# A change to a kernel

A Trainium2 kernel in raw Bass. Each change is traced through the code before it is run; then its result is given, and at the end why.

## The inputs

From the reference program:

~~~python
kernel_name = 'mk_cond_resid_d4_seqx_r4_54a409'
~~~

The reference program's inputs, by name, type and shape:

~~~text
x: float32 [32, 64, 1024]
itok_B_1_7: int32 [32]
itok_B_6_15: int32 [32]
itok_B_3_7: int32 [32]
itok_B_0_15: int32 [32]
L0_cond_weight: float32 [1024, 1024]
L0_cond_bias: float32 [1024]
L0_cond_lora_a_weights: float32 [8, 16, 1024]
L0_cond_lora_b_weights: float32 [8, 1024, 16]
L0_cond_scaling_factors: float32 [8]
L1_cond_base_weight: float32 [1024, 1024]
L1_cond_base_bias: float32 [1024]
L1_cond_lora_A_w: float32 [32, 16, 1024]
L1_cond_lora_B_w: float32 [32, 1024, 16]
L2_cond_weight: float32 [8, 1024, 1024]
L3_cond_weights: float32 [16, 64, 64]
~~~

## The kernel

This version passes the check below. Parts that the changes do not touch are left out, as marked.

~~~python
from contextlib import ExitStack
import concourse.bass as bass
from concourse import mybir
F32 = mybir.dt.float32
F32R = mybir.dt.float32r
I32 = mybir.dt.int32
ALU = mybir.AluOpType
AX = mybir.AxisListType
P = 128
BATCHES, ROWS, FEATS = 32, 64, 1024
PAIRS = BATCHES // 2
KT = FEATS // P
HK = KT // 2
RANK = 16
# ... lines 15 to 20 left out
LOW = 2 * RANK
KL = GROUPS * LOW
# ... lines 23 to 56 left out
def build(nc, xt, ids_cols, ids2_row, w0, a1_cols, wt, b0_col, b1_row, scale, a_tab, b_tab, w3, out):
    ctx = ExitStack()
    with ctx:
# ... lines 60 to 69 left out
        wm = sb("wm", [P, KT, 2, FEATS], F32R)
# ... lines 71 to 73 left out
        low_split = [sb(f"low_split{n}", [KL, P], F32R) for n in range(2)]
# ... lines 75 to 77 left out
        b1_split = side[0:KL, 1, :]
# ... lines 79 to 81 left out
        xs = ops[:, at:at + 2 * FEATS].rearrange("p (k s r) -> p k s r", s=2, r=P)
# ... lines 83 to 90 left out
        b0_split = ops[:, at:at + FEATS + RANK]
        ones_r = low_split[0]
        arena = sb("arena", [P, ARENA], F32)
        bias = sb("bias", [P, FEATS], F32)
# ... lines 95 to 107 left out
        acc_a = arena[:, AT_ACC_A:AT_ACC_A + N1_COLS]
        d_row = arena[0:1, AT_ACC_A:AT_ACC_A + N1_COLS]
        w_stage = arena[:, 0:WAITING * FEATS].rearrange("p (t n) -> p t n", n=FEATS)
        b0_stage = arena[:, AT_B:AT_B + FEATS + RANK]
        b1_stage = arena[:, AT_B:AT_B + FEATS + 1]
        x_buf = arena[:, AT_X:AT_X + FEATS].rearrange("p (b k r) -> p b k r", b=2, r=ROWS)
        x2 = arena[:, AT_X2:AT_X2 + FEATS]
        out_rows = arena[:, AT_OUT:AT_OUT + FEATS]
        b0_rows = out_rows
        def evicted(n):
            home = bias[:, :] if n % EVICTIONS < 2 else out_rows
            return home[:, (n % 2) * BANK:(n % 2 + 1) * BANK]
        d_col = sb("d_col", [KL, 1], F32)
        B = BATCHES
        ids_i = sb("ids_i", [B, 4], I32)
        ids2_i = sb("ids2_i", [B, B], I32)
        ids2 = sb("ids2", [B, B + 1], F32)
        num_col = sb("num_col", [B, 1], F32)
        num_row = sb("num_row", [B, SLOTS], F32)
        odd = sb("odd", [B, B + 1], I32)
        keys = sb("keys", [B, B + 1], F32)
        ones = sb("ones", [B, B], F32)
        same = sb("same", [B, B], F32)
        less = sb("less", [B, B], F32)
        more = sb("more", [B, B], F32)
        counts = sb("counts", [B, 4], F32)
        one_hot = sb("one_hot", [B, SLOTS], F32)
        rank_hot = sb("rank_hot", [B, MATS2 + 1], F32)
        facts = sb("facts", [B, 6], F32)
        table = sb("table", [1, T_ALL], I32)
        y_ps = psum("y_ps", [P, FEATS])
        y2_ps = psum("y2_ps", [P, FEATS])
# ... lines 140 to 145 stand in the diff
        PASS2 = (y2_ps, t_ps, y_ps)
        SPLIT = ((0, 0), (0, 1), (1, 0))
        ids_in, b0_in, b1_in, scale_in = sem("ids_in"), sem("b0_in"), sem("b1_in"), sem("scale_in")
        slot_in = [sem(f"slot_in{n}") for n in range(STAGES)]
        iota_ready, zeros_ready, ident_zero, ident_ready, acc_zero = (
            sem("iota_ready"), sem("zeros_ready"), sem("ident_zero"), sem("ident_ready"), sem("acc_zero"))
        ones_ready = sem("ones_ready")
        a1_in = [sem(f"a1_in{n}") for n in range(STAGES)]
        w0_folded, w0_hi, w0_lo = sem("w0_folded"), sem("w0_hi"), sem("w0_lo")
        a1_hi, b0_hi, b0_lo = sem("a1_hi"), sem("b0_hi"), sem("b0_lo")
        w1_folded, w1_hi, w1_lo = sem("w1_folded"), sem("w1_hi"), sem("w1_lo")
        acc_a_step, acc_w_step, acc_hi, acc_lo = (
            sem("acc_a_step"), sem("acc_w_step"), sem("acc_hi"), sem("acc_lo"))
        product_done, evictions, w1_used = sem("product_done"), sem("evictions"), sem("w1_used")
        a1_stored = [sem(f"a1_stored{n}") for n in range(EVICTIONS)]
        g_stored, b0_stored, d_stored = sem("g_stored"), sem("b0_stored"), sem("d_stored")
        b0_ready, m_hi, m_lo = sem("b0_ready"), sem("m_hi"), sem("m_lo")
        bias_done, bias_ready = sem("bias_done"), sem("bias_ready")
        order_step, order_mm = sem("order_step"), sem("order_mm")
        batches_ready, loras_ready, table_ready = sem("batches_ready"), sem("loras_ready"), sem("table_ready")
        mask_step, plan_step, plan_ready = sem("mask_step"), sem("plan_step"), sem("plan_ready")
        x_in, a_in, b_in, w3_in = sem("x_in"), sem("a_in"), sem("b_in"), sem("w3_in")
        w_in = [sem(f"w_in{n}") for n in range(WAITING)]
        stored = sem("stored")
        w_folded, w_hi, w_lo = sem("w_folded"), sem("w_hi"), sem("w_lo")
        w3_folded, w3_hi_ready, w3_lo_ready = sem("w3_folded"), sem("w3_hi_ready"), sem("w3_lo_ready")
        x_hi_ready, x_lo_ready = sem("x_hi_ready"), sem("x_lo_ready")
        a_hi_ready, a_lo_ready = sem("a_hi_ready"), sem("a_lo_ready")
        b_hi, b_again, b_lo, g_ready = sem("b_hi"), sem("b_again"), sem("b_lo"), sem("g_ready")
        low_done, low_step, low_ready = sem("low_done"), sem("low_step"), sem("low_ready")
        main_half = sem("main_half")
        y_done, x2_ready = sem("y_done"), sem("x2_ready")
# ... lines 178 to 181 left out
        first_copied, first_taken, second_copied = sem("first_copied"), sem("first_taken"), sem("second_copied")
# ... lines 183 to 187 left out
        def second_of(eng, j):
            return entry(eng, j + T_SECOND, MATS2 - 1)
# ... lines 190 to 194 left out
        def _(sp):
# ... lines 196 to 222 left out
            def load_chunk(matrix, rank, k):
                if k >= WAITING:
                    sp.wait_ge(w_lo, rank * KT + (k - WAITING + 1))
                elif not (isinstance(rank, int) and rank == 0):
# ... lines 227 to 291 left out
            def x_and_a(j):
                sp.wait_ge(x_lo_ready, 2 * j)
# ... lines 294 to 305 left out
            def behind_layer2(j):
                second, following = second_of(sp, j), next_of(sp, j)
# ... lines 308 to 316 left out
            def step(j):
                b_rows(j + 1)
                store(j - 2)
                layer3_of(j + 1)
                x_and_a(j + 2)
                after_next(j - 2)
                behind_layer2(j - 1)
# ... lines 324 to 333 left out
            with sp.Fori(2, PAIRS - 2) as j:
                step(j)
# ... lines 336 to 345 left out
            second = second_of(sp, PAIRS - 1)
# ... lines 347 to 349 left out
            for n, cols in enumerate(BANKS):
                sp.wait_ge(out_ready, PAIRS + n)
                for b in range(2):
                    sp.dma_start(out[batches[b]][:, cols], out_rows[b * ROWS:(b + 1) * ROWS, cols]).then_inc(stored, 16)
            sp.wait_ge(stored, 16 + 32 * (PAIRS - 1) + 32 * NB)
        @block.gpsimd
        def _(pool):
# ... lines 357 to 371 left out
            for k in range(KT):
                pool.wait_ge(slot_in[k % STAGES], 16 * (k // STAGES + 1))
                diag = slot(k)[:, k * P:(k + 1) * P]
                nc.gpsimd.tensor_tensor(diag, diag, ident[:, :], ALU.add).then_inc(w0_folded, 1)
            for k in range(KT):
                pool.wait_ge(slot_in[k % STAGES], 16 * KT // STAGES + 16 * (k // STAGES + 1))
                diag = slot(k)[:, k * P:(k + 1) * P]
                nc.gpsimd.tensor_tensor(diag, diag, ident[:, :], ALU.add).then_inc(w1_folded, 1)
            def fold(rank, tiles):
                for k in tiles:
                    pool.wait_ge(w_in[place(k)], rank * landed(k) + 16 * (k // WAITING + 1))
                    diag = w_stage[:, place(k), k * P:(k + 1) * P]
                    nc.gpsimd.tensor_tensor(diag, diag, ident[:, :], ALU.add).then_inc(w_folded, 1)
            def fold_w3(j):
                pool.wait_ge(w3_in, 32 * j + 32)
                nc.gpsimd.tensor_tensor(w3_stage[:, :], w3_stage[:, :], ident[:, :], ALU.add).then_inc(w3_folded, 1)
# ... lines 388 to 390 left out
            with pool.Fori(0, PAIRS - 1) as j:
                fold_w3(j + 1)
                second, following = second_of(pool, j), next_of(pool, j)
# ... lines 394 to 397 left out
            second = second_of(pool, PAIRS - 1)
# ... lines 399 to 402 left out
        def xs_of(h, part):
            return xs[:, h * HK:(h + 1) * HK, part, :].rearrange("p k (b r) -> p k b r", b=2)
# ... lines 405 to 411 left out
        def t_lo_of(h):
            return x2[:, BANKS[h]].rearrange("p (k b r) -> p k b r", b=2, r=ROWS)
        def a_of(layer):
            return a_stage[:, layer]
        def a_split_of(layer, part):
            cols = slice((2 * layer + part) * LOW, (2 * layer + part + 1) * LOW)
            return a_split[:, :, cols].rearrange("p k (b r) -> p b k r", b=2)
        def w0_blocks(k, part):
            return wm[:, :, part, k * P:(k + 1) * P]
        @block.scalar
        def _(act):
# ... lines 423 to 446 left out
            nc.scalar.mul(b0_rows, y_ps[:, :], scale_sb[:, 0:1]).then_inc(b0_ready, 1)
            def take_m(i):
                act.wait_ge(product_done, DONE_M + i + 1)
                nc.scalar.copy(wm[:, i, 0, :], PASS2[i % 3][:, :]).then_inc(m_hi, 1)
            def take_bias():
                act.wait_ge(bias_done, 1)
                act.wait_ge(g_stored, 16)
                nc.scalar.copy(bias[:, :], low_ps[:, :, :].rearrange("p n c -> p (n c)")).then_inc(bias_ready, 1)
# ... lines 455 to 458 left out
            def x_hi(j, h):
                if not (isinstance(j, int) and j == 0):
# ... lines 461 to 463 left out
            def a_hi(j):
                if not (isinstance(j, int) and j == 0):
# ... lines 466 to 470 left out
            def b_hi_part(j, layer):
                if not (isinstance(j, int) and j == 0):
                    act.wait_ge(y_done, j)
                act.wait_ge(b_in, 128 * j + 128)
                split, stage = ((b0_split, b0_stage), (b1_split, b1_stage[:, 0:FEATS]))[layer]
# ... lines 476 to 479 left out
            def b_again_parts(layer):
                split, stage = ((b0_split, b0_stage), (b1_split, b1_stage[:, 0:FEATS]))[layer]
# ... lines 482 to 499 left out
            def xs2_hi(j, h, second):
                def parts(by_batch):
                    act.wait_ge(t_done, 2 * j + (h + 1))
                    if not (isinstance(j, int) and j == 0):
# ... lines 504 to 510 left out
            def x2_hi(j):
                act.wait_ge(x2_ready, j + 1)
                if not (isinstance(j, int) and j == 0):
                    act.wait_ge(t_done, 2 * j)
                nc.scalar.copy(x2_split[:, 0, :], x2).then_inc(x2_hi_ready, 1)
            def split_w3(j):
                act.wait_ge(w3_folded, j + 1)
                if not (isinstance(j, int) and j == 0):
                    act.wait_ge(t_done, 2 * j)
                nc.scalar.copy(w3_split[:, 0, :], w3_stage[:, :]).then_inc(w3_hi_ready, 1)
            def take_out(j):
                second = second_of(act, j)
                with act.If(second != 0):
                    act.wait_ge(l2_done, j + 1)
                    nc.scalar.copy(out_rows[BY_SECOND, :], y2_ps[ROWS:P, :]).then_inc(second_copied, 1)
                with act.Else():
# ... lines 527 to 529 left out
                    nc.scalar.copy(out_rows, y2_ps[:, :]).then_inc(out_ready, 1)
            def take_last_out(j):
                second = second_of(act, j)
                act.wait_ge(stored, 32 * j + 16)
                with act.If(second != 0):
                    convert_second(second, j, range(KT))
                    copy_first(j)
                    for n, cols in enumerate(BANKS):
                        act.wait_ge(l2_done, j + (1 + n))
                        nc.scalar.copy(out_rows[BY_SECOND, cols], y2_ps[ROWS:P, cols]).then_inc(second_copied, 1)
                with act.Else():
                    for n, cols in enumerate(BANKS):
                        act.wait_ge(l2_done, j + (1 + n))
                        nc.scalar.copy(out_rows[:, cols], y_ps[:, cols]).then_inc(out_ready, 1)
            def copy_first(j):
                act.wait_ge(tile_used, KT * j + KT)
                nc.scalar.copy(out_rows[BY_FIRST, :], y_ps[0:ROWS, :]).then_inc(first_copied, 1)
# ... lines 547 to 550 left out
            def behind_layer2(j, second, its_second, last=False):
# ... lines 552 to 557 left out
                xs2_hi(j + 1, 0, its_second)
# ... lines 559 to 564 left out
                with act.Else():
                    act.sem_inc(first_copied, 1)
                    act.sem_inc(first_taken, 1)
# ... lines 568 to 570 left out
            def first_step():
                act.wait_ge(product_done, DONE_M + KT)
                a_hi(1)
                split_w3(0)
                convert_first((6,))
                x_hi(1, 0)
                convert_first((7,))
                x_hi(1, 1)
                b_hi_part(1, 0)
                b_again_parts(0)
                x2_hi(0)
                b_hi_part(1, 1)
                b_again_parts(1)
            def second_step():
                a_hi(2)
                x_hi(2, 0)
                second, its_second = second_of(act, 0), second_of(act, 1)
                xs2_hi(0, 0, second)
                xs2_hi(0, 1, second)
                x_hi(2, 1)
                split_w3(1)
                x2_hi(1)
                behind_layer2(0, second, its_second)
                for layer in range(2):
                    b_again_parts(layer)
            def step(j, last=False):
                before, second, its_second = next_of(act, j - 2), second_of(act, j - 1), second_of(act, j)
                take_out(j - 2)
                xs2_hi(j - 1, 1, second)
                second_half_of(before, j - 2, SECOND_HALF[:1])
                if not last:
                    a_hi(j + 1)
                split_w3(j)
                second_half_of(before, j - 2, SECOND_HALF[1:2])
                if not last:
                    x_hi(j + 1, 0)
                second_half_of(before, j - 2, SECOND_HALF[2:])
                if not last:
                    x_hi(j + 1, 1)
                x2_hi(j)
                behind_layer2(j - 1, second, its_second, last)
                if not last:
                    for layer in range(2):
                        b_again_parts(layer)
# ... lines 615 to 632 left out
            first_step()
            second_step()
            with act.Fori(2, PAIRS - 1) as j:
                step(j)
            step(PAIRS - 1, last=True)
            j = PAIRS
            take_out(j - 2)
            xs2_hi(j - 1, 1, second_of(act, j - 1))
# ... lines 641 to 643 left out
        def _(dve):
# ... lines 645 to 654 left out
            def masks():
# ... lines 656 to 666 left out
                nc.vector.tensor_scalar(ones_r[:, :], low_mask[:, :], 0.0, 1.0, ALU.mult, ALU.add).then_inc(ones_ready, 1)
# ... lines 668 to 680 left out
            def order_the_batches():
# ... lines 682 to 688 left out
                then(nc.vector.tensor_reduce(counts[:, 0:1], less[:, :], AX.X, ALU.add))
                settled()
                then(nc.vector.tensor_tensor(keys[:, :], odd[:, :], ids2[:, :], ALU.add))
# ... lines 692 to 694 left out
                then(nc.vector.tensor_reduce(counts[:, 1:2], less[:, :], AX.X, ALU.add))
# ... lines 696 to 703 left out
            def rank_the_matrices():
# ... lines 705 to 708 left out
                then(nc.vector.tensor_scalar(counts[:, 1:2], id2, 1.0, counts[:, 3:4], ALU.add, ALU.mult))
# ... lines 710 to 714 left out
            def plan_layer2():
                def slots(first, n=PAIRS):
                    return table[:, T_RANK + first:T_RANK + first + 2 * n].rearrange("o (j s) -> o s j", s=2)[:, 0, :]
                mine, its_second, of_next = slots(0), slots(1, PAIRS), slots(2, PAIRS)
# ... lines 719 to 722 left out
                nc.vector.tensor_tensor(second, its_second, mine, ALU.subtract).then_inc(plan_step, 1)
                nc.vector.tensor_tensor(following, of_next, its_second, ALU.subtract).then_inc(plan_step, 1)
                dve.wait_ge(plan_step, 2)
                nc.vector.tensor_tensor(second, second, its_second, ALU.mult)
                nc.vector.tensor_tensor(following, following, of_next, ALU.mult).then_inc(plan_ready, 1)
            def split_slot(k):
# ... lines 729 to 740 left out
                else:
                    dve.wait_ge(acc_a_step, k)
                    nc.vector.scalar_tensor_tensor(out=acc_a, in0=a1_fp32, scalar=b0_sb[:, k:k + 1], in1=acc_a,
                                                   op0=ALU.mult, op1=ALU.add).then_inc(acc_a_step, 1)
            def split_w1(k):
# ... lines 746 to 752 left out
                nc.vector.scalar_tensor_tensor(out=acc_w, in0=slot(k)[:, 0:FEATS], scalar=b0_sb[:, k:k + 1], in1=acc_w,
                                               op0=ALU.mult, op1=ALU.add).then_inc(acc_w_step, 1)
# ... lines 755 to 759 left out
            def take_m(i):
                dve.wait_ge(m_hi, i + 1)
                nc.vector.tensor_tensor(wm[:, i, 1, :], PASS2[i % 3][:, :], wm[:, i, 0, :], ALU.subtract).then_inc(m_lo, 1)
            def x_lo(j, h):
                dve.wait_ge(x_hi_ready, 2 * j + (h + 1))
                nc.vector.tensor_tensor(xs_of(h, 1), x_of(h), xs_of(h, 0), ALU.subtract).then_inc(x_lo_ready, 1)
# ... lines 766 to 770 left out
            def b_lo_part(j, layer):
                split, stage = ((b0_split, b0_stage), (b1_split, b1_stage[:, 0:FEATS]))[layer]
                hi = group(layer, HI)
                dve.wait_ge(b_hi, 2 * j + (1 + layer))
                if layer == 1:
                    nc.vector.tensor_copy(d_col[hi, :], b1_stage[hi, FEATS:])
                nc.vector.tensor_tensor(split[group(layer, B_LO), :], stage[hi, :], split[hi, :],
                                        ALU.subtract).then_inc(b_lo, 1)
            def b_lo_parts(j):
                for layer in range(2):
                    b_lo_part(j, layer)
            def couple(j):
                dve.wait_ge(b_lo, 2 * j + 1)
                dve.wait_ge(b_again, 2 * j + 1)
                if not (isinstance(j, int) and j == 0):
                    dve.wait_ge(low_done, 2 * j)
                nc.vector.tensor_tensor(g_split[:, group(1, HI)].rearrange("p (b r) -> p b r", b=2),
                                        g_mask[:, :].rearrange("p (b r) -> p b r", b=2),
                                        b0_split[:, FEATS:].unsqueeze(1).to_broadcast([KL, 2, RANK]),
                                        ALU.mult).then_inc(g_ready, 1)
            def sum_low(j, layer):
# ... lines 792 to 797 left out
                if layer == 0:
                    nc.vector.tensor_tensor(total, by_hi, mask, ALU.mult).then_inc(low_step, 1)
                else:
                    dve.wait_ge(b_lo, 2 * j + 2)
                    nc.vector.scalar_tensor_tensor(out=total, in0=by_hi, scalar=d_col[rows, 0:1], in1=mask,
                                                   op0=ALU.add, op1=ALU.mult).then_inc(low_step, 1)
                dve.wait_ge(low_step, 9 * j + (4 * layer + 2))
                nc.vector.tensor_tensor(total, total, part, ALU.add).then_inc(low_step, 1)
            def split_low(j, layer):
                hi, a_lo = group(layer, HI), group(layer, A_LO)
                rows = slice(hi.start, a_lo.stop)
                total, split = low_sum[rows, :], low_split[layer]
                dve.wait_ge(low_step, 9 * j + (4 * layer + 3 + layer))
                if not (isinstance(j, int) and j == 0):
                    dve.wait_ge(y_done, j)
                nc.vector.tensor_copy(split[rows, :], total).then_inc(low_step, 1)
                nc.vector.tensor_copy(split[group(layer, B_LO), :], low_sum[hi, :])
                dve.wait_ge(low_step, 9 * j + (4 * layer + 4 + layer))
                nc.vector.tensor_tensor(split[group(layer, LOW_LO), :], low_sum[hi, :], split[hi, :],
                                        ALU.subtract).then_inc(low_ready, 1)
            def finish_low(j):
                rows = slice(group(1, HI).start, group(1, A_LO).stop)
                dve.wait_ge(low_done, 2 * j + 2)
                dve.wait_ge(low_step, 9 * j + 7)
                nc.vector.tensor_tensor(low_sum[rows, :], low_ps[rows, 1, 0:P], low_sum[rows, :], ALU.add).then_inc(low_step, 1)
                split_low(j, 1)
            def convert(rank, tiles):
                for k in tiles:
                    dve.wait_ge(w_hi, rank * KT + (k + 1))
                    nc.vector.tensor_tensor(ring[:, k, 1, :], w_stage[:, place(k), :], ring[:, k, 0, :],
                                            ALU.subtract).then_inc(w_lo, 1)
            def take_x2(j):
# ... lines 830 to 836 stand in the diff
                    dve.wait_ge(t_lo_ready, at)
                    nc.vector.tensor_tensor(t_lo_of(h), t_lo_of(h), xs2_of(h, 0, by_batch), ALU.subtract).then_inc(t_lo_left, 1)
                    dve.wait_ge(t_lo_left, at)
                    nc.vector.tensor_tensor(xs2_of(h, 1, by_batch), t_of(0), t_lo_of(h), ALU.add).then_inc(xs2_lo_ready, 1)
                with dve.If(second != 0):
                    left_and_summed(True)
                with dve.Else():
                    left_and_summed(False)
            def x2_lo(j):
                dve.wait_ge(x2_hi_ready, j + 1)
                nc.vector.tensor_tensor(x2_split[:, 1, :], x2, x2_split[:, 0, :], ALU.subtract).then_inc(x2_lo_ready, 1)
            def split_w3(j):
                dve.wait_ge(w3_hi_ready, j + 1)
                nc.vector.tensor_tensor(w3_split[:, 1, :], w3_stage[:, :], w3_split[:, 0, :], ALU.subtract).then_inc(w3_lo_ready, 1)
            def second_half_of(rank, tiles):
                with dve.If(rank != 0):
                    convert(rank, tiles)
            def add_first(j):
                dve.wait_ge(first_copied, j + 1)
                nc.vector.tensor_tensor(out_rows[BY_FIRST, :], y_ps[ROWS:P, :], out_rows[BY_FIRST, :],
                                        ALU.add).then_inc(first_taken, 1)
            def take_out(j):
                second = second_of(dve, j)
                with dve.If(second != 0):
                    dve.wait_ge(second_copied, j + 1)
                    nc.vector.tensor_tensor(out_rows[BY_SECOND, :], y2_ps[0:ROWS, :], out_rows[BY_SECOND, :],
                                            ALU.add).then_inc(out_ready, 1)
            def take_last_out(j):
                second = second_of(dve, j)
                with dve.If(second != 0):
                    convert(second, range(KT))
                    add_first(j)
                    for n, cols in enumerate(BANKS):
                        dve.wait_ge(second_copied, j + (1 + n))
                        nc.vector.tensor_tensor(out_rows[BY_SECOND, cols], y2_ps[0:ROWS, cols], out_rows[BY_SECOND, cols],
                                                ALU.add).then_inc(out_ready, 1)
            def behind_layer2(j, second, its_second, last=False):
                following = next_of(dve, j)
                with dve.If(second != 0):
                    convert(second, FIRST_HALF)
                with dve.Else():
                    if not last:
                        b_lo_parts(j + 2)
                xs2_lo(j + 1, 0, its_second)
                with dve.If(second != 0):
                    convert(second, SECOND_HALF)
                    add_first(j)
                    if not last:
                        b_lo_parts(j + 2)
                with dve.If(following != 0):
                    convert(following, FIRST_HALF)
            def first_step():
                sum_low(0, 0)
                split_low(0, 0)
                sum_low(0, 1)
                finish_low(0)
                a_lo(1)
                split_w3(0)
                convert(0, (6,))
                x_lo(1, 0)
# ... lines 897 to 915 stand in the diff
                take_x2(1)
                x2_lo(1)
                behind_layer2(0, second, its_second)
            def step(j, last=False):
                before, second, its_second = next_of(dve, j - 2), second_of(dve, j - 1), second_of(dve, j)
                take_out(j - 2)
                sum_low(j, 0)
                split_low(j, 0)
                couple(j)
                sum_low(j, 1)
                xs2_lo(j - 1, 1, second)
                second_half_of(before, SECOND_HALF[:1])
                finish_low(j)
                if not last:
                    a_lo(j + 1)
                split_w3(j)
                second_half_of(before, SECOND_HALF[1:2])
                if not last:
                    x_lo(j + 1, 0)
                second_half_of(before, SECOND_HALF[2:])
                take_x2(j)
                if not last:
                    x_lo(j + 1, 1)
                x2_lo(j)
                behind_layer2(j - 1, second, its_second, last)
            masks()
            for k in range(KT):
                split_slot(k)
            start_the_order()
            for k in range(KT):
                split_w1(k)
            split_accs()
# ... lines 948 to 954 left out
            for h in range(2):
                x_lo(0, h)
# ... lines 957 to 966 left out
            first_step()
            second_step()
            with dve.Fori(2, PAIRS - 1) as j:
                step(j)
            step(PAIRS - 1, last=True)
            j = PAIRS
            xs2_lo(j - 1, 1, second_of(dve, j - 1))
# ... lines 974 to 977 left out
        def _(pe):
            def warm_up():
                for n in range(WARM_UPS):
                    nc.tensor.matmul(y_ps[:, 0:P], ident[:, :], ident[:, :], start=True, stop=True)
# ... lines 982 to 1005 left out
            def a1_products():
                for k in range(KT):
                    pe.wait_ge(w0_hi, k + 1)
                    for i in range(KT):
                        nc.tensor.matmul(PASS1[i], wm[:, i, 0, k * P:(k + 1) * P], a1[:, k, 0, :], start=k == 0, stop=False)
                    pe.wait_ge(w0_lo, k + 1)
                    for i in range(KT):
                        for part_w, part_a in SPLIT[1:]:
                            op = nc.tensor.matmul(PASS1[i], wm[:, i, part_w, k * P:(k + 1) * P], a1[:, k, part_a, :],
                                                  start=False, stop=k == KT - 1 and part_w == 1)
                        if k == KT - 1:
                            op.then_inc(product_done, 1)
            def g_products():
                pe.wait_ge(evictions, 1)
                pe.wait_ge(b0_lo, KT)
                for k in range(KT):
                    for part_w, part_a in SPLIT:
                        op = nc.tensor.matmul(PASS1[0], b0_side[:, part_w, k, :], a1[:, k, part_a, :],
                                              start=k == 0 and part_w == part_a, stop=k == KT - 1 and part_w == 1)
                op.then_inc(product_done, 1)
            def by_w1(to, left, last=False):
                for k in range(KT):
                    pe.wait_ge(w1_lo, k + 1)
                    for part_w, part_r in SPLIT:
                        for cols in BANKS:
                            op = nc.tensor.matmul(to[:, cols], left(part_w, k), ring[:, k, part_r, cols],
                                                  start=k == 0 and part_w == part_r, stop=k == KT - 1 and part_w == 1)
                    if last and k < KT - 1:
                        op.then_inc(w1_used, 1)
                op.then_inc(product_done, 1)
            def m_products(i):
                if i == 0:
                    pe.wait_ge(evictions, 6)
                elif i == 1:
                    pe.wait_ge(evictions, KT + 1)
                elif i == 2:
                    pe.wait_ge(b0_ready, 1)
                else:
                    pe.wait_ge(m_lo, i - 2)
                by_w1(PASS2[i % 3], lambda part, k: wm[:, i, part, k * P:(k + 1) * P], last=i == KT - 1)
            def bias_products():
                pe.wait_ge(acc_lo, 2)
                pe.wait_ge(ones_ready, 1)
                pe.wait_ge(table_ready, 1)
                for n, cols in enumerate(BANKS):
                    for part in range(2):
                        op = nc.tensor.matmul(low_ps[:, n, :], ones_r[:, :], acc_w_split[:, part, cols],
                                              start=part == 0, stop=part == 1)
                op.then_inc(bias_done, 1)
            def d_products():
                pe.wait_ge(bias_ready, 1)
                for part in range(2):
                    op = nc.tensor.matmul(low_ps[:, 0, :], ones_r[:, :], acc_a_split[:, part, :],
                                          start=part == 0, stop=part == 1)
                op.then_inc(bias_done, 1)
            def low_products(j):
                pe.wait_ge(x_lo_ready, 2 * j + 2)
                pe.wait_ge(a_lo_ready, j + 1)
                if not (isinstance(j, int) and j == 0):
                    pe.wait_ge(low_ready, 2 * j)
                for k in range(KT):
# ... lines 1067 to 1079 stand in the diff
                pe.wait_ge(low_ready, 2 * j + 1)
                pe.wait_ge(g_ready, j + 1)
                nc.tensor.matmul(low_ps[:, 1, 0:P], g_split[:, :], low_split[0][:, :], start=True,
                                 stop=True).then_inc(low_done, 1)
            def lora_b(j):
                pe.wait_ge(low_ready, 2 * j + 2)
# ... lines 1086 to 1093 stand in the diff
                    pe.wait_ge(x2_lo_ready, j + 1)
                    pe.wait_ge(w3_lo_ready, j + 1)
                if not (isinstance(j, int) and j == 0 and h == 0):
                    pe.wait_ge(xs2_lo_ready, 2 * j + h)
                for k in range(HK):
                    cols = slice((h * HK + k) * P, (h * HK + k + 1) * P)
                    to = t_ps[:, 2 * k * P:2 * (k + 1) * P]
                    for part_x in range(2):
                        op = nc.tensor.matmul(to, x2_split[:, part_x, cols], w3_split[:, :, :].rearrange("p s r -> p (s r)"),
                                              start=part_x == 0, stop=part_x == 1)
                op.then_inc(t_done, 1)
            def layer2_half(y, h, between=None):
                for k in (FIRST_HALF, SECOND_HALF)[h]:
                    ends_half = k in (HK - 1, KT - 1)
                    if between and k == KT - 1:
                        between()
                    for part_x, part_w in SPLIT:
                        for cols in BANKS:
                            op = nc.tensor.matmul(y[:, cols], xs2[:, k, part_x, :], ring[:, k, part_w, cols],
                                                  start=k == 0 and part_x == part_w, stop=k == KT - 1 and part_x == 1)
                            if ends_half and part_x == 1 and cols is BANKS[0]:
                                op.then_inc(tile_used, 1)
                    if ends_half:
                        op.then_inc(half_used if k == HK - 1 else l2_done, 1)
                    else:
                        op.then_inc(tile_used, 1)
            def layer2_by_banks(y):
                for cols in BANKS:
                    for k in SECOND_HALF:
                        for part_x, part_w in SPLIT:
                            op = nc.tensor.matmul(y[:, cols], xs2[:, k, part_x, :], ring[:, k, part_w, cols],
                                                  start=False, stop=k == KT - 1 and part_x == 1)
                    op.then_inc(l2_done, 1)
            def layer2(i, between, y=y2_ps, last=False):
                rank, second = first_rank(pe, i), second_of(pe, i)
                def batch_half(to, h, batch, tiles=False, between=None):
                    for k in (FIRST_HALF, SECOND_HALF)[h]:
                        if not tiles:
                            pe.wait_ge(w_lo, second * KT + (k + 1))
                        if between and k == KT - 1:
                            between(1)
                        for part_w in range(2):
                            for cols in BANKS:
                                op = nc.tensor.matmul(to[:, cols], xs2_batches[:, k, batch].rearrange("p s r -> p (s r)"), ring[:, k, part_w, cols],
                                                      start=k == 0 and part_w == 0, stop=k == KT - 1 and part_w == 1)
# ... lines 1139 to 1142 left out
                def batch_by_banks(to, batch):
                    for cols in BANKS:
                        for k in SECOND_HALF:
                            for part_w in range(2):
                                op = nc.tensor.matmul(to[:, cols], xs2_batches[:, k, batch].rearrange("p s r -> p (s r)"), ring[:, k, part_w, cols],
                                                      start=False, stop=k == KT - 1 and part_w == 1)
                        op.then_inc(l2_done, 1)
                with pe.If(second != 0):
                    pe.wait_ge(x2_ready, PAIRS if last else i + 2)
                    pe.wait_ge(xs2_lo_ready, 2 * i + 1)
                    pe.wait_ge(w_lo, rank * KT + HK)
                    batch_half(y_ps, 0, 1, tiles=True)
                    between(0)
                    pe.wait_ge(xs2_lo_ready, 2 * i + 2)
                    pe.wait_ge(w_lo, rank * KT + KT)
                    batch_half(y_ps, 1, 1, tiles=True)
                    if not (isinstance(i, int) and i == 0):
                        pe.wait_ge(out_ready, i)
                    batch_half(y2_ps, 0, 0)
                    if last:
                        pe.wait_ge(w_lo, second * KT + KT)
                        batch_by_banks(y2_ps, 0)
                    else:
                        batch_half(y2_ps, 1, 0, between=between)
                with pe.Else():
                    if last:
                        pe.wait_ge(x2_ready, PAIRS)
                    elif not (isinstance(i, int) and i == 0):
                        pe.wait_ge(out_ready, i)
                    pe.wait_ge(xs2_lo_ready, 2 * i + 1)
                    pe.wait_ge(w_lo, rank * KT + HK)
                    layer2_half(y, 0)
                    between(0)
                    pe.wait_ge(xs2_lo_ready, 2 * i + 2)
                    pe.wait_ge(w_lo, rank * KT + KT)
                    if last:
# ... lines 1179 to 1202 stand in the diff
            g_products()
            pe.wait_ge(evictions, 4)
            by_w1(y_ps, lambda part, k: b0_side[:, part, k, :])
            same_products()
            m_products(0)
            place_products()
            m_products(1)
            rank_products()
            m_products(2)
            bias_products()
            m_products(3)
            d_products()
            for i in range(4, KT):
# ... lines 1216 to 1225 stand in the diff
           L1_cond_base_bias, L1_cond_lora_A_w, L1_cond_lora_B_w, L2_cond_weight, L3_cond_weights):
    import numpy as np
    import concourse.bacc as bacc
    from concourse.bass_utils import run_bass_kernel_spmd
    def arr(a):
        return np.asarray(a)
    ids = np.stack([arr(i) for i in (itok_B_0_15, itok_B_3_7, itok_B_1_7, itok_B_6_15)], axis=1)
    b0_cols = arr(L0_cond_lora_b_weights).transpose(1, 0, 2).reshape(FEATS, N0_COLS)
    weights = np.concatenate([arr(L1_cond_base_weight)[None], arr(L2_cond_weight)])
    scale = np.broadcast_to(arr(L0_cond_scaling_factors)[:, None, None], (N_LORA0, RANK, 1)).reshape(N0_COLS, 1)
    arrays = {
        "xt": arr(x).reshape(BATCHES, ROWS, KT, P).transpose(0, 3, 2, 1).reshape(BATCHES, P, KT * ROWS),
        "ids_cols": ids.astype(np.int32),
        "ids2_row": arr(itok_B_3_7).reshape(1, BATCHES).astype(np.int32),
        "w0": np.concatenate([arr(L0_cond_weight), b0_cols], axis=1).reshape(KT, P, FEATS + N0_COLS),
        "a1_cols": arr(L1_cond_lora_A_w).transpose(2, 0, 1).reshape(KT, P, N1_COLS),
        "wt": weights.transpose(0, 2, 1).reshape(1 + MATS2, KT, P, FEATS),
        "b0_col": arr(L0_cond_bias).reshape(KT, P).T,
        "b1_row": arr(L1_cond_base_bias).reshape(1, FEATS),
        "scale": scale,
        "a_tab": arr(L0_cond_lora_a_weights).reshape(N_LORA0, RANK, KT, P).transpose(0, 3, 2, 1).reshape(N_LORA0, P, KT * RANK),
        "b_tab": arr(L1_cond_lora_B_w).transpose(0, 2, 1),
        "w3": arr(L3_cond_weights),
    }
    arrays = {name: np.ascontiguousarray(a) for name, a in arrays.items()}
    nc = bacc.Bacc("TRN2", target_bir_lowering=False, num_devices=1, dynamic_dma_scratch_size=1024)
    args = {name: nc.dram_tensor(name, a.shape, mybir.dt.from_np(a.dtype), kind="ExternalInput").ap()
            for name, a in arrays.items()}
    out = nc.dram_tensor("out", (BATCHES, ROWS, FEATS), F32, kind="ExternalOutput").ap()
    build(nc, out=out, **args)
    return run_bass_kernel_spmd(nc, [arrays], core_ids=[0]).results[0]["out"]
~~~

## The check

Each version is built for the chip and then run in the instruction-level simulator with its race detector on. The run must end, and the outputs must be finite and agree with the reference within bounds. A version can fail by a data race, a semaphore race, a deadlock, NaN or inf, wrong values, a read of memory that it has not written, or a refusal by the build. The simulator fills memory that was never written with NaN and refuses most reads of bytes that still belong to an earlier tile.

## Change 1, to the kernel above

~~~diff
--- before.py
+++ after.py
@@ -140,6 +140,8 @@
         t_ps = psum("t_ps", [P, FEATS])
         low_ps = psum("low_ps", [P, 2, BANK])
         sums_ps, table_ps = low_ps[:, 0, :], low_ps[0:1, 1, :]
+        def main_ps(j):
+            return y2_ps if isinstance(j, int) and j == 0 else y_ps
         BANKS = [slice(n * BANK, (n + 1) * BANK) for n in range(NB)]
         PASS1 = [t_ps[:, BANKS[0]], t_ps[:, BANKS[1]], y_ps[:, BANKS[0]], y_ps[:, BANKS[1]],
                  y2_ps[:, BANKS[0]], y2_ps[:, BANKS[1]], low_ps[:, 0, :], low_ps[:, 1, :]]
@@ -830,7 +832,7 @@
                 dve.wait_ge(y_done, j + 1)
                 if not (isinstance(j, int) and j == 0):
                     dve.wait_ge(xs2_lo_ready, 2 * j)
-                nc.vector.tensor_tensor(x2, y_ps[:, :], bias[:, :], ALU.add).then_inc(x2_ready, 1)
+                nc.vector.tensor_tensor(x2, main_ps(j)[:, :], bias[:, :], ALU.add).then_inc(x2_ready, 1)
             def xs2_lo(j, h, second):
                 at = 2 * j + (h + 1)
                 def left_and_summed(by_batch):
@@ -897,19 +899,19 @@
                 convert(0, (7,))
                 x_lo(1, 1)
                 take_x2(0)
+                b_lo_part(1, 0)
+                x2_lo(0)
+                b_lo_part(1, 1)
                 sum_low(1, 0)
                 split_low(1, 0)
-                b_lo_part(1, 0)
                 couple(1)
-                x2_lo(0)
-                b_lo_part(1, 1)
                 sum_low(1, 1)
             def second_step():
+                second, its_second = second_of(dve, 0), second_of(dve, 1)
+                xs2_lo(0, 0, second)
+                x_lo(2, 0)
                 finish_low(1)
                 a_lo(2)
-                x_lo(2, 0)
-                second, its_second = second_of(dve, 0), second_of(dve, 1)
-                xs2_lo(0, 0, second)
                 xs2_lo(0, 1, second)
                 x_lo(2, 1)
                 split_w3(1)
@@ -1067,13 +1069,13 @@
                     op = nc.tensor.matmul(low_ps[:, 0, 0:2 * P], a_split[:, k, :], xs[:, k].rearrange("p s r -> p (s r)"),
                                           start=k == 0, stop=k == KT - 1)
                 op.then_inc(low_done, 1)
-            def main_part(h, between=None):
+            def main_part(j, h, between={}):
                 for k in (FIRST_HALF, SECOND_HALF)[h]:
-                    if between and k == KT - 1:
-                        between()
+                    if k in between:
+                        between[k]()
                     for part_x, part_w in SPLIT:
                         for cols in BANKS:
-                            op = nc.tensor.matmul(y_ps[:, cols], xs[:, k, part_x, :], wm[:, k, part_w, cols],
+                            op = nc.tensor.matmul(main_ps(j)[:, cols], xs[:, k, part_x, :], wm[:, k, part_w, cols],
                                                   start=k == 0 and part_x == part_w, stop=False)
                 op.then_inc(main_half, 1)
             def between_loras(j):
@@ -1086,8 +1088,8 @@
                 pe.wait_ge(b_lo, 2 * j + 2)
                 pe.wait_ge(b_again, 2 * j + 2)
                 for cols in BANKS:
-                    nc.tensor.matmul(y_ps[:, cols], low_split[0][:, :], b0_split[:, cols], start=False, stop=False)
-                    op = nc.tensor.matmul(y_ps[:, cols], low_split[1][:, :], b1_split[:, cols], start=False, stop=True)
+                    nc.tensor.matmul(main_ps(j)[:, cols], low_split[0][:, :], b0_split[:, cols], start=False, stop=False)
+                    op = nc.tensor.matmul(main_ps(j)[:, cols], low_split[1][:, :], b1_split[:, cols], start=False, stop=True)
                 op.then_inc(y_done, 1)
             def transposes(j, h):
                 if h == 0:
@@ -1179,24 +1181,31 @@
                         layer2_by_banks(y)
                     else:
                         layer2_half(y, 1, between=lambda: between(1))
-            def step(j, before=1):
+            def first_step():
+                low_products(0)
+                pe.wait_ge(m_lo, KT - 1)
+                main_part(0, 0)
+                between_loras(0)
+                pe.wait_ge(m_lo, KT)
+                main_part(0, 1)
+                lora_b(0)
+            def second_step():
+                pe.wait_ge(x_lo_ready, 3)
+                main_part(1, 0)
+                low_products(1)
+                transposes(0, 0)
+                main_part(1, 1, {KT - 2: lambda: between_loras(1), KT - 1: lambda: transposes(0, 1)})
+                lora_b(1)
+                layer2(0, lambda h: transposes(1, h))
+            def step(j):
                 low_products(j)
-                if not (isinstance(j, int) and j == 0):
-                    pe.wait_ge(x2_ready, j)
-                else:
-                    pe.wait_ge(m_lo, KT - 2)
-                if before >= 2:
-                    pe.wait_ge(first_taken, j - 1)
-                main_part(0)
+                pe.wait_ge(x2_ready, j)
+                pe.wait_ge(first_taken, j - 1)
+                main_part(j, 0)
                 between_loras(j)
-                if before == 0:
-                    pe.wait_ge(m_lo, KT)
-                if before == 1:
-                    transposes(0, 0)
-                main_part(1, (lambda: transposes(0, 1)) if before == 1 else None)
+                main_part(j, 1)
                 lora_b(j)
-                if before >= 1:
-                    layer2(j - 1, lambda h: transposes(j, h))
+                layer2(j - 1, lambda h: transposes(j, h))
             pe.wait_ge(ident_ready, 1)
             warm_up()
             a1_products()
@@ -1216,10 +1225,10 @@
                 m_products(i)
             pe.wait_ge(bias_ready, 2)
             pe.wait_ge(plan_ready, 1)
-            step(0, before=0)
-            step(1)
+            first_step()
+            second_step()
             with pe.Fori(2, PAIRS) as j:
-                step(j, before=2)
+                step(j)
             layer2(PAIRS - 1, lambda h: None, y=y_ps, last=True)
 def kernel(x, itok_B_1_7, itok_B_6_15, itok_B_3_7, itok_B_0_15, L0_cond_weight, L0_cond_bias,
            L0_cond_lora_a_weights, L0_cond_lora_b_weights, L0_cond_scaling_factors, L1_cond_base_weight,
~~~

### Trace

1. Hunks in order.
 - `main_ps(j)` is new: `y2_ps` for the Python integer 0, otherwise `y_ps`.
 - `take_x2` reads `main_ps(j)`.
 - DVE `first_step` moves `b_lo_part(1, 0)`, `x2_lo(0)`, `b_lo_part(1, 1)` ahead of `sum_low(1, 0)`. DVE `second_step` moves `xs2_lo(0, 0)` and `x_lo(2, 0)` ahead of `finish_low(1)` and `a_lo(2)`.
 - `main_part` takes `j` and a dict of callbacks.
 - `lora_b` writes `main_ps(j)`.
 - PE `step` is split into `first_step`, `second_step` and `step`. Pair 1's first main half now precedes `low_products(1)`, without a wait on `x2_ready`.
 - The calls at the end follow.

2. Is every use of the new bank consistent? Pair 0's `main_part(0, h)`, `lora_b(0)` and `take_x2(0)` all receive the integer 0, so all use `y2_ps`. Pair 1 receives integer 1; in the loops `j` is a loop register; DVE's last step has `j` = 15. All of these select `y_ps`. `main_part` runs k = 0 first with `start=True` for each bank, and later matmuls accumulate in the same banks. One output per `cols` fits one bank.

3. Is `y2_ps` free when pair 0 starts? `PASS2 = (y2_ps, t_ps, y_ps)`, so i = 6 uses `y2_ps`, i = 7 `t_ps`, i = 5 `y_ps`. The last reads of i = 6 are the ACT copy (`m_hi` = 7) and the DVE subtract, which waits for `m_hi` 7 and raises `m_lo` to 7. The new wait is `pe.wait_ge(m_lo, KT - 1)`, that is 7. The former value, 6, would have been short for this bank, but it was raised. `main_part(0, 1)` reads wm tiles up to 7 and has `m_lo` 8 before it. Both halves are covered.

4. Is `y_ps` free for `main_part(1, 0)`, with the `x2_ready` wait gone? Pair 0's main product no longer touches it, so `take_x2(0)` reads other banks. Its last user was i = 5, whose readers ended by `m_lo` 6, and PE has waited for 8. The Trainium skill's PSUM page makes two engines collide on the same bank and quadrant; here DVE reads `y2_ps` while PE writes `y_ps`, in different banks.

5. Is pair 1's x there? `pe.wait_ge(x_lo_ready, 3)`: pair 0 gives 2, `x_lo(1, 0)` the third. It waits for `x_hi_ready` 3 and fills part 1 of half 0, so both parts of k = 0 to 3 are written. Half 1 is covered by `low_products(1)`, which waits for `x_lo_ready` 4 before `main_part(1, 1)`.

6. May `x_hi(2, 0)` overwrite half 0 while `low_products(1)` still reads it? `main_half` now reaches 3 before those reads. The waits inside `x_hi` are left out, so a wait on `main_half` alone would no longer cover them. ACT's `second_step` issues `a_hi(2)` first, and that rewrites `a_split`, which `low_products(1)` reads as well. A guard for that rewrite must follow `low_products(1)`, and ACT, a strict FIFO, would carry it to `x_hi(2, 0)`. The guard itself is in left-out lines 466 to 470, so this is not fully proved, but the printed order gives a natural cover. `x_hi(2, 1)` concerns half 1, whose main reads end after `low_products(1)` in any case.

7. Does the DVE order deadlock in `first_step`? `take_x2(0)` needs `y_done` 1. `lora_b(0)` needs `low_ready` 2, supplied by `finish_low(0)` earlier, and pair 0's `b_lo`, `b_again`. Next, `b_lo_part(1, 0)` needs `b_hi` 3. ACT runs `b_hi_part(1, 0)` after `y_done` 1, then `b_again_parts(0)`, `x2_hi(0)` (`x2_ready` 1), `b_hi_part(1, 1)`, which is the order DVE now follows. `sum_low(1, 0)` needs `low_products(1)`, whose waits are `x_lo_ready` 4, `a_lo_ready` 2, `low_ready` 2, all raised earlier in DVE order. No cycle.

8. Does PE's order in `second_step` close a cycle with DVE?
 - `transposes(0, 0)` needs `x2_lo_ready` 1 and `w3_lo_ready` 1; DVE's move of `x2_lo(0)` puts it ahead of `sum_low(1, 0)`, so this is met. `t_done` = 1.
 - At k = 6, `between_loras(1)` needs `low_ready` 3 and `g_ready` 2: `split_low(1, 0)` and `couple(1)`, both at the end of DVE's first step. `low_done` = 4.
 - At k = 7, `transposes(0, 1)` needs `xs2_lo_ready` 1. DVE's `xs2_lo(0, 0)` needs only `t_lo_ready` 1, from ACT after `t_done` 1; ACT gets there past `a_hi(2)` and `x_hi(2, 0)`, which belong to work PE finished earlier. `finish_low(1)`, waiting for `low_done` 4, now stands behind `xs2_lo(0, 0)`, and that did not depend on it.
 - `lora_b(1)` needs `low_ready` 4, from `finish_low(1)`. `y_done` = 2.
 The chain runs out.

9. Do moved DVE operations break a buffer? `d_col` for pair 1 is written before `sum_low(1, 0)`; its former reader `sum_low(0, 1)` has been settled through `low_step`, and its next reader `sum_low(1, 1)` waits for `b_lo` 4. The rewritten B rows were last read by `lora_b(0)`, and `b_hi_part(1, 0)` waits for `y_done` 1. The order of `low_step` increments is unchanged: `sum_low`, `split_low`, `sum_low`, `finish_low`, with no foreign increment inserted. `a_lo(2)` still precedes `x_lo(2, 1)`, so `x_lo_ready` 6, awaited by `x_and_a(3)`, still implies it.

10. Can `layer2(0)` overwrite `y2_ps` before `take_x2(0)` has read it? With `second != 0`, PE waits for `x2_ready` 2, past the first. Otherwise `out_ready` is skipped for i = 0, so is anything left? `transposes(0, 0)` waited for `x2_lo_ready` 1, which followed `x2_hi_ready` 1 and thus `x2_ready` 1. The read has ended. In the first branch `y_ps` is also safe, since `x2_ready` 2 is pair 1's read.

11. The loop from j = 2: `step(2)` waits `low_ready` 4, `x2_ready` 2, `first_taken` 1, the same values as before. The callbacks dict is empty there. `t_ps` at pair 0 was last read under `m_lo` 8.

12. Forecast: the counts and bank uses agree and no cycle appears. The riskiest access is ACT's overwrite of xs half 0 for pair 2 against `low_products(1)`; `a_hi(2)`, queued before it and itself rewriting an operand of that product, is the line that covers it, with its own wait left out. A pass is the likely result.

Verdict before the run: it passes the check (chance of passing: 85 in 100).

### Result

The version passed the check. It also gave the right result on a Trainium2 chip.

## Why change 1 passed

A near version failed with a data race:

~~~text
PsumBankConflict: PSUM bank conflict (core 0): PE WRITE(y2_ps) and the earlier Activation READ(y2_ps) both use PSUM bank 2, partitions 0-31, and nothing orders them: the earlier instruction is Activation instruction #63 and engine PE is only synchronized with Activation instructions through #56.
Prior Instruction I-2810 : ACT TensorCopy wait:S[product_done]>=17 out=[dt.float32r@wm_set+12288:[[16384, 128], [1, 1024]]] in=[dt.float32@y2_ps_set:[[1024, 128], [1, 1024]]]  update:S[m_hi]++1
[cut]
~~~

From that version to this one:

~~~diff
--- before.py
+++ after.py
@@ -900,17 +900,17 @@
                 x_lo(1, 1)
                 take_x2(0)
+                b_lo_part(1, 0)
+                x2_lo(0)
+                b_lo_part(1, 1)
                 sum_low(1, 0)
                 split_low(1, 0)
-                b_lo_part(1, 0)
                 couple(1)
-                x2_lo(0)
-                b_lo_part(1, 1)
                 sum_low(1, 1)
             def second_step():
+                second, its_second = second_of(dve, 0), second_of(dve, 1)
+                xs2_lo(0, 0, second)
+                x_lo(2, 0)
                 finish_low(1)
                 a_lo(2)
-                x_lo(2, 0)
-                second, its_second = second_of(dve, 0), second_of(dve, 1)
-                xs2_lo(0, 0, second)
                 xs2_lo(0, 1, second)
                 x_lo(2, 1)
@@ -1184,5 +1184,5 @@
             def first_step():
                 low_products(0)
-                pe.wait_ge(m_lo, KT - 2)
+                pe.wait_ge(m_lo, KT - 1)
                 main_part(0, 0)
                 between_loras(0)
~~~

Pair 0's main product now goes to `y2_ps`, and that is where the change could most easily have broken. `PASS2 = (y2_ps, t_ps, y_ps)` makes i = 6 the last M product in `y2_ps`. ACT's `take_m(6)` copies that bank, then DVE's `take_m(6)` reads it in the subtraction that raises `m_lo` to 7. `pe.wait_ge(m_lo, KT - 1)` waits for 7, so both reads end before `main_part(0, 0)` writes.

The near version waits for `KT - 2`, which is 6 and covers the products only up to i = 5. The message names this pair: a PE write of `y2_ps` against an Activation read of `y2_ps`. The prior instruction, I-2810, writes `wm_set+12288`; one i takes 2 × 1024 = 2048 elements, and 12288 / 2048 = 6. PE was synchronized only through Activation #56, and the read is #63.

The old kernel could wait for 6 because pair 0 then wrote `y_ps`, whose last M product is i = 5.

The deciding rule comes from the message: nothing may leave two engines' accesses to one PSUM bank and partitions unordered. The Trainium skill's PSUM page agrees that a TensorE write beside a ScalarE read of one bank and quadrant is an error. The near version on a chip: not run.

The trace in hindsight. Step 3 decided it: it matched `y2_ps` to i = 6, found 7 in the new wait, and said that 6 "would have been short for this bank". The near run shows exactly that.

Step 8 has one false phrase: `xs2_lo(0, 0)` "needs only `t_lo_ready` 1". The code also waits for `t_lo_left` 1, which the same function raises one instruction earlier, so the conclusion stands.

Step 6 rested on the left-out waits of `x_hi` and `a_hi`, and step 8 on them too where it let ACT get past both. The pass settles those doubts for this run, without showing which lines do it. The remaining counts, such as `low_done` 4 and `x_lo_ready` 6, agree with the code.

To carry over. When a product is moved to another PSUM bank in a rotation, find the last earlier product in that bank and recount the wait on its readers. A count that was enough for the old bank can be one short for the new one.
